# A change to a kernel

A Trainium2 kernel in raw Bass. Each change is traced through the code before it is run; then its result is given, and at the end why.

## The inputs

From the reference program:

~~~python
kernel_name = 'mk_seq_preln_d1_jaxref_r8_e315f4'
~~~

The reference program's inputs, by name, type and shape:

~~~text
L0_attn_x: float32 [1, 2048, 128]
L0_attn_W_in: float32 [576, 128]
L0_attn_dw_weight: float32 [256, 4]
L0_attn_dw_bias: float32 [256]
L0_attn_W_bc: float32 [4096, 256]
L0_attn_W_out: float32 [128, 256]
L0_attn_skip: float32 [256]
L0_attn_A_log: float32 [32, 32]
L0_attn_dt_bias: float32 [32]
L0_ffn_W1: float32 [512, 128]
L0_ffn_b1: float32 [512]
L0_ffn_W2: float32 [128, 512]
L0_ffn_b2: float32 [128]
L0_ffn_scale: float32 []
~~~

## The kernel

This version passes the check below. Parts that the changes do not touch are left out, as marked.

~~~python
from contextlib import ExitStack
import numpy as np
import concourse.bass as bass
from concourse import mybir
F32 = mybir.dt.float32
BF16 = mybir.dt.bfloat16
ALU = mybir.AluOpType
ACT = mybir.ActivationFunctionType
P = 128
T = 2048
DM = 128
DI = 256
NH = 32
NS = 32
DH = DI // NH
KC = 4
FF = 512
L = 32
TB = 256
NB = T // TB
CH = TB // L
G = NH // 4
GC = G * CH
HG = GC // 2
TT = T // P
NQ = 4
U = G * TB
LN_EPS = 1e-5
NORM_EPS = 1e-8
DT_MIN, DT_MAX, K_MAX = 1e-4, 0.1, 0.5
FG = 4
FT = T // FG
def mixer_kernel(nc, a):
    with ExitStack() as ctx:
        def sb(name, shape, dt=F32):
            return ctx.enter_context(nc.sbuf_tensor(name, shape, dt))
        def sem(name):
            return ctx.enter_context(nc.semaphore(name))
        w_in = sb("w_in", [P, 2 * DI + 2 * NH])
# ... lines 40 to 56 left out
        xnT = sb("xnT", [P, T])
# ... lines 58 to 60 left out
        raw = sb("raw", [P, NQ, GC, L])
# ... lines 62 to 65 left out
        pd = sb("pd", [P, GC, L + 1])
        pi = sb("pi", [P, GC, L + 1])
# ... lines 68 to 70 left out
        Z = sb("Z", [P, 2, GC, L + 1])
        S = sb("S", [P, 2, GC, L + 1])
        E = sb("E", [P, 2, GC, L])
        C = sb("C", [P, 2, GC, L])
        VR = sb("VR", [P, 2, TB + KC - 1])
        V = sb("V", [P, 2, TB])
        GS = sb("GS", [P, 2, TB])
        YG = sb("YG", [P, 2, TB])
# ... lines 79 to 81 left out
        VT = YG[:, :, :].rearrange("p a (c l) -> p a c l", l=L)
# ... lines 83 to 89 left out
            "p (k g d) -> p k g d", k=2, g=G) for i in range(3))
        conv = raw_flat[:, 1, 1408:1920].rearrange("p (h t) -> p h t", h=2)
        kin = raw_flat[:, 2, 0:1024].rearrange("p (c k g d) -> p c k g d", c=CH, k=2, g=G)
        hist = raw_flat[:, 3, 0:1024].rearrange("p (c k g d) -> p c k g d", c=CH, k=2, g=G)
        st = [carry] + [hist[:, c] for c in range(1, CH)] + [carry]
        GM = raw[:, 0]
        ET = raw[:, 2:4]
        sq = C[:, 0].rearrange("p a b -> p (a b)").rearrange("p (k c) -> p k c", k=2)
        xT4 = raw[:, 0].rearrange("p a b -> p (a b)")
        xres = raw[:, 2].rearrange("p a b -> p (a b)")
        xsplit = [raw[:, 1].rearrange("p a b -> p (a b)").bitcast(BF16)[:, T * k:T * k + T] for k in range(2)]
        xsplit.append(raw[:, 3].rearrange("p a b -> p (a b)").bitcast(BF16)[:, 0:T])
        xin = E[:, 0].rearrange("p a b -> p (a b)").rearrange("p (i d) -> p i d", d=DM)
# ... lines 103 to 115 left out
        ps = ctx.enter_context(nc.psum_tensor("ps", [P, 8, 512], F32))
        psf = ps[:, :, :].rearrange("p b c -> p (b c)")
        def slot(gh):
            return psf[:, 1024 * gh:1024 * gh + 1024]
        def slot3(gh):
            return slot(gh).rearrange("p (a l) -> p a l", l=L)
# ... lines 122 to 131 left out
        d_out = sem("d_out")
        pd_ready = sem("pd_ready")
# ... lines 134 to 139 left out
        val_mm = sem("val_mm")
        vr_ready = sem("vr_ready")
# ... lines 142 to 151 left out
        rt_step = sem("rt_step")
        rt3_ready = sem("rt3_ready")
        r_mm = sem("r_mm")
        normed = sem("normed")
        ec = sem("ec")
        ec_pool = sem("ec_pool")
# ... lines 158 to 163 left out
        gm_ready = sem("gm_ready")
        k_mm = sem("k_mm")
# ... lines 166 to 181 left out
        o_mm = sem("o_mm")
        o_step = sem("o_step")
        stored = sem("stored")
        REC = 2 * 2 * L
        EC = 22
        RT = 15
        ORDER = ((0, 0), (1, 0), (0, 1), (1, 1), (2, 0), (3, 0), (2, 1), (3, 1))
        PRO_XN = 2 * TT + 2 + 1
        PRO_EXP = 2 * TT + 2 + TT + 3
        PRO_PAR = PRO_EXP + 21
        PRO_SPLIT = PRO_PAR + 4
        PRO_ACT = 1 + 4 + 3 + 4
        FV_XN = 4 + TT
# ... lines 195 to 198 left out
        NLOAD = len(loads) + 7
        @block.sync
        def _(sp):
            sp.dma_start(xin, a["x"].rearrange("(i p) d -> p i d", p=P)).then_inc(x_loaded, 16)
            for dst, src in loads:
                full = dst[:, :] if len(dst.shape) == 2 else dst[:, :, :]
                sp.dma_start(full, src).then_inc(w_loaded, 16)
            sp.dma_start(dt_bias[:, :], a["dt_bias"].partition_broadcast(P)).then_inc(w_loaded, 16)
            for r in range(0, P, NH):
                sp.dma_start(a_exp[r:r + 32, :], a["A_log"]).then_inc(w_loaded, 16)
            for half in range(2):
                sp.dma_start(w_bc[:, half, :], a["w_bc"][half]).then_inc(w_loaded, 16)
            xtiles = a["x"].rearrange("(b i p) d -> b p i d", i=2, p=P)
            x4_dram = a["x4"]
            sp.wait_ge(pro_act, PRO_ACT)
            sp.dma_start(x4_dram, xT4).then_inc(x4_stored, 16)
            sp.wait_ge(x4_stored, 16)
            x4_blocks = x4_dram.rearrange("p (b t) -> b p t", t=TB)
            for k in range(3):
                if k == 0:
                    sp.wait_ge(pro, PRO_SPLIT)
                sp.dma_start(a["x4b"][NH * k:NH * k + NH, :], xsplit[k][0:NH, :]).then_inc(x4_stored, 16)
            sp.wait_ge(x4_stored, 64)
            x4b_blocks = a["x4b"].rearrange("p (b t) -> b p t", t=TB)
            def block_rows(b):
                sp.dma_start(x4[:, :], x4_blocks[b]).then_inc(x4_ready, 16)
                sp.dma_start(x4b[:, :], x4b_blocks[b]).then_inc(x4_ready, 16)
                sp.wait_ge(x_loaded, 16)
                sp.wait_ge(x1_ready, b + 1)
                sp.dma_start(xt[:, :, :], xtiles[b]).then_inc(xt_loaded, 16)
            block_rows(0)
            with sp.Fori(1, NB) as b:
                sp.wait_ge(x4_stored, 64)
                sp.wait_ge(rt_step, RT * b)
                block_rows(b)
            sp.wait_ge(w_mm, 8 * NB)
            sp.dma_start(w1, a["w1"]).then_inc(ffn_w, 16)
            sp.dma_start(w2, a["w2"]).then_inc(ffn_w, 16)
            sp.dma_start(b2b, a["b2"].partition_broadcast(P)).then_inc(ffn_w, 16)
            sp.dma_start(b1, a["b1"]).then_inc(ffn_w, 16)
            sp.dma_start(scale, a["scale"].partition_broadcast(P)).then_inc(ffn_w, 16)
            sp.wait_ge(fv, FV_XN)
            sp.dma_start(lt[0:1, :].rearrange("o (t d) -> o t d", d=DM), xn2[1:17, 0, :]).then_inc(lt_moved, 16)
            yd = a["y"].rearrange("(i p) d -> p i d", p=P)
            for f in range(FG):
                sp.wait_ge(o_step, 2 * (f + 1))
                sp.dma_start(yd[:, 4 * f:4 * f + 4, :], yout[:, 4 * f:4 * f + 4, :]).then_inc(stored, 16)
            sp.wait_ge(stored, 16 * FG)
        @block.tensor
        def _(pe):
            def d_rows(b):
                pe.wait_ge(x4_ready, 32 * b + 32)
                pe.wait_ge(normed, 8 * b)
                for gh in range(2):
                    for g4 in range(4):
                        g = 4 * gh + g4
                        mm = pe.matmul(slot(gh)[:, TB * g4:TB * g4 + TB], coef[:, P * g:P * g + P], x4[:, :],
                                       start=True, stop=True)
                    mm.then_inc(coef_mm, 1)
            def dt_rows(b):
                for gh in range(2):
                    pe.wait_ge(d_out, 2 * b + gh + 1)
                    for g4 in range(4):
                        g = 4 * gh + g4
                        mm = pe.matmul(slot(gh)[:, TB * g4:TB * g4 + TB], sel3[:, P * g:P * g + P], x4b[:, :],
                                       start=True, stop=True)
                    mm.then_inc(coef_mm, 1)
            def value_gate(b):
                pe.wait_ge(gm_ready, 8 * b)
                for k in range(2):
                    for half in range(2):
                        col = DI * k + P * half
                        mm = pe.matmul(ps[:, 6 + k, TB * half:TB * half + TB], w_in[:, col:col + P],
                                       xnT[:, bass.ts(b, TB)], start=True, stop=True)
                    mm.then_inc(val_mm, 1)
            def bc_products(b):
                def sums(k):
                    q, gh = k // 2, k % 2
                    pe.wait_ge(sq_ready, 8 * b + k + 1)
                    for g4 in range(4):
                        g = 4 * gh + g4
                        mm = pe.matmul(ps[32 * q:32 * q + 32, 4, 0:TB], band[:, 28 - 4 * g:60 - 4 * g],
                                       sq[:, k % 2, TB * g4:TB * g4 + TB], start=(g == 0), stop=(g == G - 1))
                    mm.then_inc(nrm_mm, 1)
                pe.wait_ge(v_ready, 2 * b + 2)
                pe.wait_ge(coef_used, 10 * b + 10)
                pe.wait_ge(yg_step, 3 * b)
                for k in range(8):
                    q, gh = k // 2, k % 2
                    if k >= 2:
                        pe.wait_ge(raw_ready, 8 * b + k - 1)
                    for g4 in range(4):
                        col = (q * G + 4 * gh + g4) * P
                        for half in range(2):
                            mm = pe.matmul(slot(gh)[:, TB * g4:TB * g4 + TB], w_bc[:, half, col:col + P],
                                           V[:, half, :], start=(half == 0), stop=(half == 1))
                    mm.then_inc(w_mm, 1)
                    if k >= 1:
                        sums(k - 1)
                sums(7)
            def scales(b):
                pe.wait_ge(raw_ready, 8 * b + 8)
                for k, (q, gh) in enumerate(ORDER):
                    if k in (0, 4):
                        pe.wait_ge(rt3_ready, 8 * b + k + 4)
                        pe.wait_ge(rt_step, RT * b + (8 if k == 0 else RT))
                    if k >= 2:
                        pe.wait_ge(normed, 8 * b + k - 1)
                    for g4 in range(4):
                        g = 4 * gh + g4
                        mm = pe.matmul(slot(k % 2)[:, TB * g4:TB * g4 + TB], sel3[:, P * g:P * g + P], rt3[:, q, :],
                                       start=True, stop=True)
                    mm.then_inc(r_mm, 1)
            def scores(b, gh, between=lambda: None):
                pe.wait_ge(ec, EC * b + 11 * gh + 11)
                pe.wait_ge(ec_pool, 6 * b + 3 * gh + 3)
                pe.wait_ge(kraw_ready, 2 * b + gh + 1)
                if gh == 0:
                    pe.wait_ge(x1_ready, b + 1)
                    pe.wait_ge(vr_ready, b + 1)
                    pe.wait_ge(gate_ready, b + 1)
                else:
                    pe.wait_ge(gm_ready, 8 * b + 4)
                pe.sem_inc(begun, 1)
                for m in range(HG // 4):
                    if m == 2:
                        between()
                    for r in range(4):
                        for comp in range(2):
                            for j in range(4):
                                bank = (j + r) % 4
                                gc = HG * gh + (HG // 4) * bank + m
                                rows = slice(32 * j, 32 * j + 32)
                                mm = pe.matmul(ps[rows, 4 + bank, L * m:L * m + L], E[rows, comp, gc, :],
                                               C[rows, comp, gc, :], start=(comp == 0), stop=(comp == 1))
                mm.then_inc(g_mm, 1)
            def chunk_inputs(b, gh):
                pe.wait_ge(et_ready, 4 * b + 2 * gh + 2)
                pe.wait_ge(ub_ready, 32 * b + 32)
                if gh == 0:
                    pe.wait_ge(root, 2 * b + 2)
                else:
                    pe.wait_ge(gm_ready, 8 * b + 4)
                pe.sem_inc(begun, 1)
                for c in range(CH):
                    for comp in range(2):
                        for g4 in range(4):
                            gc = (4 * gh + g4) * CH + c
                            col = 4 * DH * (2 * c + comp)
                            mm = pe.matmul(ps[32 * g4:32 * g4 + 32, 4, col:col + 4 * DH], ET[:, comp, gc, :],
                                           ub[:, gc, :], start=True, stop=True)
                mm.then_inc(k_mm, 1)
            def outputs(b):
                pe.wait_ge(gm_ready, 8 * b + 8)
                for c in range(CH):
                    pe.wait_ge(vb_ready, 32 * b + 4 * c + 5)
                    for g in range(G):
                        gc = g * CH + c
                        out = ps[32 * (g % 4):32 * (g % 4) + 32, 4, (g // 4) * TB + c * L:(g // 4) * TB + c * L + L]
                        pe.matmul(out, ub[:, gc, :], GM[:, gc, :], start=True, stop=False)
                        pe.matmul(out, vb[:, c % 2, 0, g, :], C[:, 0, gc, :], start=False, stop=False)
                        mm = pe.matmul(out, vb[:, c % 2, 1, g, :], C[:, 1, gc, :], start=False, stop=True)
                    mm.then_inc(y_mm, 1)
                pe.wait_ge(yg_step, 3 * b + 3)
                for i in range(2):
                    for half in range(2):
                        mm = pe.matmul(ps[:, 5, DM * i:DM * i + DM], YG[:, half, P * i:P * i + P], w_out[:, half, :],
                                       start=(half == 0), stop=(half == 1))
                mm.then_inc(out_mm, 1)
            pe.wait_ge(w_loaded, 16 * NLOAD)
            for i in range(TT):
                pe.wait_ge(pro, PRO_XN + i)
                pe.transpose(psf[:, DM * i:DM * i + DM], xin[:, i, :], ident[:, :]).then_inc(pro_pe, 1)
            for i in range(TT):
                pe.wait_ge(pro_act, 1 + i // 4 + 1)
                mm = pe.matmul(psf[:, 2048 + 64 * i:2048 + 64 * i + 64], xnT[:, P * i:P * i + P],
                               w_in[:, 2 * DI:], start=True, stop=True)
            mm.then_inc(pro_pe, 1)
            pe.wait_ge(pro, PRO_PAR)
            for i in range(TT):
                mm = pe.transpose(psf[:, P * i:P * i + P], par[:, i].rearrange("p k h -> p (k h)"), ident[:, :])
            mm.then_inc(pro_pe, 1)
            pe.wait_ge(pro_act, PRO_ACT)
            d_rows(0)
            dt_rows(0)
            value_gate(0)
            bc_products(0)
            scales(0)
            with pe.Fori(1, NB) as b:
                chunk_inputs(b - 1, 0)
                d_rows(b)
                scores(b - 1, 0, lambda: dt_rows(b))
                chunk_inputs(b - 1, 1)
                scores(b - 1, 1)
                value_gate(b)
                outputs(b - 1)
                bc_products(b)
                scales(b)
            for gh in range(2):
                chunk_inputs(NB - 1, gh)
                scores(NB - 1, gh)
            outputs(NB - 1)
            for i in range(TT):
                pe.wait_ge(fv, 4 + i + 1)
                pe.transpose(psf[:, DM * i:DM * i + DM], xn2[:, i, :], ident[:, :]).then_inc(fp, 1)
            pe.wait_ge(lt_moved, 16)
            pe.wait_ge(x1_ready, NB + 1)
            def token(t, lo=0, n=DM, step=1):
                return lt[0:1, (t - 1) * DM + lo:(t - 1) * DM + lo + (n - 1) * step + 1:step]
            for r in range(4):
                pe.matmul(ps[:, 4, DM * r:DM * r + DM], token(2 + 2 * r), token(1 + 2 * r), start=True, stop=True)
            for q in range(4):
                for r in range(4):
                    mm = pe.matmul(ps[:, 5, DM * q + 32 * r:DM * q + 32 * r + 32], token(10 + 2 * r),
                                   token(9 + 2 * r, q, 32, 4), start=True, stop=True)
            mm.then_inc(fp, 1)
            def hidden(f):
                for hb in range(4):
                    pe.wait_ge(fa, f + 2)
                    pe.wait_ge(fv, FV_XN + 3)
                    k = 4 * f + hb
                    if k >= 2:
                        pe.wait_ge(h_ready, k - 1)
                    pe.matmul(ps[:, 6 + k % 2, :], w1[:, P * hb:P * hb + P], xn2T[:, FT * f:FT * f + FT],
                              start=True, stop=True).then_inc(h_mm, 1)
            def back(f):
                pe.wait_ge(h_ready, 4 * f + 4)
                if f >= 2:
                    pe.wait_ge(o_step, 2 * f - 3)
                for i in range(4):
                    for hb in range(4):
                        mm = pe.matmul(ps[:, 4 + f % 2, DM * i:DM * i + DM], hT[:, f % 2, hb, P * i:P * i + P],
                                       w2[:, hb, :], start=(hb == 0), stop=(hb == 3))
                mm.then_inc(o_mm, 1)
# ... lines 433 to 438 left out
        def _(act):
            def d_copies(b):
                for gh in range(2):
                    act.wait_ge(coef_mm, 4 * b + gh + 1)
                    if gh == 0:
                        act.wait_ge(rec_a, REC * b)
                    act.activation(bt[:, HG * gh:HG * gh + HG, 1:], slot3(gh), ACT.Copy).then_inc(d_out, 1)
            def inverse_products(b):
                act.wait_ge(pd_ready, b + 1)
                act.activation(bt[:, :, 1:], pd[:, :, 1:], ACT.Ln).then_inc(ln_ready, 1)
                act.wait_ge(ln_ready, b + 1)
                act.activation(pi[:, :, 1:], bt[:, :, 1:], ACT.Exp, scale=-1.0).then_inc(pi_ready, 1)
            def values(b, gh, j):
                if gh == 0 and j == 0:
                    act.wait_ge(ub_zero, 1)
                    act.wait_ge(vt_ready, b + 1)
                for g4 in range(4):
                    gc = (4 * gh + g4) * CH
                    act.activation(ub[32 * j:32 * j + 32, gc:gc + CH, DH * j:DH * j + DH],
                                   VT[32 * g4:32 * g4 + 32, gh, :, DH * j:DH * j + DH],
                                   ACT.Copy).then_inc(ub_ready, 1)
            def front(b):
                act.wait_ge(val_mm, 2 * b + 1)
                act.wait_ge(tail_ready, b + 1)
                act.activation(VR[:, :, KC - 1:], ps[:, 6, :].rearrange("p (h t) -> p h t", h=2),
                               ACT.Copy).then_inc(vr_ready, 1)
                act.wait_ge(conv_step, 8 * b + 8)
                act.wait_ge(yg_step, 3 * b)
                for half in range(2):
                    act.activation(V[:, half, :], conv[:, half, :], ACT.Silu,
                                   bias=conv_b[:, half:half + 1]).then_inc(v_ready, 1)
                act.wait_ge(val_mm, 2 * b + 2)
                act.activation(GS[:, :, :], ps[:, 7, :].rearrange("p (h t) -> p h t", h=2),
                               ACT.Silu).then_inc(gate_ready, 1)
                for k in range(8):
                    q, gh = k // 2, k % 2
                    act.wait_ge(w_mm, 8 * b + k + 1)
                    if k >= 2:
                        act.wait_ge(nrm_mm, 8 * b + k - 1)
                    if k == 2:
                        act.wait_ge(st_ready, 16 * b + 1)
                    act.activation(sq[:, k % 2, :], slot(gh), ACT.Square).then_inc(sq_ready, 1)
                    act.activation(raw[:, q, HG * gh:HG * gh + HG, :], slot3(gh), ACT.Copy).then_inc(raw_ready, 1)
                    values(b, k // 4, k % 4)
                    if k == 4:
                        roots(b, 0)
                    if k == 6:
                        scale_moves(b, 0)
                roots(b, 1)
                scale_moves(b, 1)
            def roots(b, part):
                act.wait_ge(nrm_mm, 8 * b + 4 * part + 4)
                rows = slice(64 * part, 64 * part + 64)
                act.activation(rt[rows, :], ps[rows, 4, 0:TB], ACT.Sqrt).then_inc(root, 1)
            def scale_moves(b, part):
                for k, src in enumerate((rt_hi, rt_mid)):
                    act.wait_ge(rt_step, RT * b + 8 * part + (4, 6)[k] - part)
                    for q in (2 * part, 2 * part + 1):
                        act.activation(rt3[NH * k:NH * k + NH, q, :], src[NH * q:NH * q + NH, :],
                                       ACT.Copy).then_inc(rt3_ready, 1)
            def input_copy(b, gh):
                act.wait_ge(k_mm, 2 * b + gh + 1)
                act.wait_ge(ec, EC * b + 11 * gh + 11)
                act.activation(kraw[gh], ps[:, 4, :].rearrange("p (a m) -> p a m", m=4 * DH),
                               ACT.Copy).then_inc(kraw_ready, 1)
            def input_moves(b, gh):
                act.wait_ge(kraw_ready, 2 * b + gh + 1)
                for j in range(4):
                    for g4 in range(4):
                        act.activation(kin[32 * j:32 * j + 32, :, :, 4 * gh + g4, :].rearrange("p c k d -> p (c k) d"),
                                       kraw[gh][32 * g4:32 * g4 + 32, :, DH * j:DH * j + DH],
                                       ACT.Copy).then_inc(kin_ready, 1)
            def spread_states(b):
                for c in range(CH):
                    act.wait_ge(st_ready, 16 * b + 2 * c + 1)
                    if c >= 2:
                        act.wait_ge(y_mm, 8 * b + c - 1)
                    for j in range(4):
                        rows = slice(32 * j, 32 * j + 32)
                        act.activation(vb[rows, c % 2, :, :, DH * j:DH * j + DH], st[c][rows],
                                       ACT.Copy).then_inc(vb_ready, 1)
            act.wait_ge(pro, 2 * TT + 1)
            act.activation(ln_rstd[:, :], ln_mv[:, :, 1], ACT.Sqrt).then_inc(pro_act, 1)
            for k in range(4):
                act.wait_ge(pro_pe, 4 * k + 4)
                act.activation(xnT[:, 512 * k:512 * k + 512], ps[:, k, :], ACT.Copy).then_inc(pro_act, 1)
            act.wait_ge(w_loaded, 16 * NLOAD)
            act.wait_ge(pro, PRO_EXP)
            act.activation(tmpf[:, 0:2], tmpf[:, 2:4], ACT.Exp).then_inc(pro_act, 1)
            act.activation(a_exp[:, :], a_exp[:, :], ACT.Exp).then_inc(pro_act, 1)
            act.activation(a_ch[:, :], a_ch[:, :], ACT.Exp).then_inc(pro_act, 1)
            act.wait_ge(pro_pe, TT + 2)
            for k in range(4):
                act.activation(xT4[:, 512 * k:512 * k + 512], ps[:, k, :], ACT.Copy).then_inc(pro_act, 1)
            d_copies(0)
            inverse_products(0)
            front(0)
            with act.Fori(1, NB) as b:
                input_copy(b - 1, 0)
                input_moves(b - 1, 0)
                d_copies(b)
                input_copy(b - 1, 1)
                inverse_products(b)
                spread_states(b - 1)
                front(b)
            input_copy(NB - 1, 0)
            input_moves(NB - 1, 0)
            input_copy(NB - 1, 1)
            spread_states(NB - 1)
            act.wait_ge(fv, 2)
            act.activation(ln_rstd[:, :], ln_mv[:, :, 1], ACT.Sqrt).then_inc(fa, 1)
            for k in range(FG):
                act.wait_ge(fp, 4 * k + 4)
                act.activation(xn2T[:, 512 * k:512 * k + 512], ps[:, k, :], ACT.Copy).then_inc(fa, 1)
            for k in range(4 * FG):
                f, hb = k // 4, k % 4
# ... lines 555 to 557 left out
                act.activation(hT[:, f % 2, hb, :], ps[:, 6 + k % 2, :], ACT.Gelu,
                               bias=b1[:, hb:hb + 1]).then_inc(h_ready, 1)
        @block.gpsimd
        def _(pool):
            def sums(b, gh):
                r = slice(HG * gh, HG * gh + HG)
                pool.wait_ge(ec, EC * b + 11 * gh + 4)
                pool.tensor_tensor(E[:, 1, r], C[:, 0, r], E[:, 1, r], ALU.subtract).then_inc(ec_pool, 1)
                pool.wait_ge(ec, EC * b + 11 * gh + 6)
                pool.tensor_tensor(E[:, 0, r], E[:, 0, r], C[:, 1, r], ALU.subtract).then_inc(ec_pool, 1)
                pool.wait_ge(ec, EC * b + 11 * gh + 9)
                pool.tensor_tensor(C[:, 0, r], C[:, 0, r], raw[:, 0, r], ALU.add).then_inc(ec_pool, 1)
            def states(b):
                pool.wait_ge(kin_ready, 32 * b + 32)
                pool.wait_ge(psi_ready, 2 * b + 2)
                for c in range(CH):
                    pool.wait_ge(st_ready, 16 * b + 2 * c + 1)
                    pool.tensor_tensor(st_t[:, :], st[c][:, :], kin[:, c], ALU.add).then_inc(st_step, 1)
                    pool.wait_ge(st_step, 24 * b + 3 * c + 1)
                    for i, dst in enumerate((st_z, st_s)):
                        m = psi_end[:, i, :, :, c].unsqueeze(3).broadcast_to([P, 2, G, DH])
                        pool.tensor_tensor(dst[:, :], st_t[:, :], m, ALU.mult).then_inc(st_step, 1)
                    if c == CH - 1:
                        pool.wait_ge(vb_ready, 32 * b + 5)
                    for i, src in enumerate((st_z, st_s)):
                        pool.wait_ge(st_step, 24 * b + 3 * c + 2 + i)
                        pool.tensor_tensor(st[c + 1][:, i], src[:, 0], src[:, 1], ALU.add).then_inc(st_ready, 1)
            pool.memset(ub[:, :, :], 0.0).then_inc(ub_zero, 1)
            pool.memset(bt[:, :, 0:1], 0.0).then_inc(zeroed, 1)
            pool.memset(VR[:, :, 0:KC - 1], 0.0).then_inc(zeroed, 1)
            pool.memset(carry[:, :], 0.0).then_inc(st_ready, 1)
            pool.memset(vb[:, :], 0.0).then_inc(vb_ready, 1)
            pool.memset(Z[:, 0, :, 0:1], 1.0).then_inc(zeroed, 1)
            pool.memset(Z[:, 1, :, 0:1], 0.0).then_inc(zeroed, 1)
            pool.memset(S[:, 0, :, 0:1], 0.0).then_inc(zeroed, 1)
            pool.memset(S[:, 1, :, 0:1], 1.0).then_inc(zeroed, 1)
            pool.memset(one[:, :], 1.0).then_inc(zeroed, 1)
            pool.wait_ge(zeroed, 7)
            pool.wait_ge(pro_act, PRO_ACT)
            for gh in range(2):
                sums(0, gh)
            with pool.Fori(1, NB) as b:
                states(b - 1)
                for gh in range(2):
                    sums(b, gh)
            states(NB - 1)
        @block.vector
        def _(dve):
            def input_moves(b):
                dve.wait_ge(kraw_ready, 2 * b + 2)
                for j in range(4):
                    for g4 in range(4):
                        dve.tensor_copy(kin[32 * j:32 * j + 32, :, :, 4 + g4, :].rearrange("p c k d -> p (c k) d"),
                                        kraw[1][32 * g4:32 * g4 + 32, :, DH * j:DH * j + DH]).then_inc(kin_ready, 1)
            def coefficients(b, mask=lambda b: None):
                dve.wait_ge(d_out, 2 * b + 2)
                dve.tensor_tensor_scan(pd[:, :, :].rearrange("p a l -> p (a l)"), bt[:, :, :].rearrange("p a l -> p (a l)"),
                                       one[:, 0:1].broadcast_to([P, GC * (L + 1)]), 1.0, ALU.mult, ALU.max
                                       ).then_inc(pd_ready, 1)
                dve.wait_ge(pd_ready, b + 1)
                for g in range(G):
                    r = slice(CH * g, CH * g + CH)
                    if g % 4 == 0:
                        dve.wait_ge(coef_mm, 4 * b + 3 + g // 4)
                    dve.scalar_tensor_tensor(out=alpha[:, r], in0=slot3(g // 4)[:, CH * (g % 4):CH * (g % 4) + CH],
                                             scalar=a_ch[:, g:g + 1], in1=pd[:, r, 0:L], op0=ALU.mult,
                                             op1=ALU.mult).then_inc(coef_used, 1)
                mask(b)
                dve.wait_ge(pi_ready, b + 1)
                dve.tensor_tensor(bt[:, :, 1:], pd[:, :, 1:], pi[:, :, 1:], ALU.mult).then_inc(newton, 1)
                dve.wait_ge(newton, 2 * b + 1)
                dve.scalar_tensor_tensor(out=pi[:, :, 1:], in0=bt[:, :, 1:], scalar=2.0, in1=pi[:, :, 1:],
                                         op0=ALU.subtract, op1=ALU.mult, reverse0=True).then_inc(newton, 1)
                dve.wait_ge(newton, 2 * b + 2)
                for gh in range(2):
                    r = slice(HG * gh, HG * gh + HG)
                    dve.tensor_tensor(bt[:, r, 1:], slot3(gh), pi[:, r, 1:], ALU.mult).then_inc(coef_used, 1)
            def recursion(b, between):
                dve.wait_ge(coef_used, 10 * b + 10)
                for k in range(L):
                    if k in between:
                        between[k](b)
                    for i, (coefs, src, dst) in enumerate(((alpha[:, :, k], S[:, :, :, k], Z),
                                                           (bt[:, :, k + 1], Z[:, :, :, k + 1], S))):
                        n = 4 * k + 2 * i
                        for gh in range(2):
                            r = slice(HG * gh, HG * gh + HG)
                            if n:
                                dve.wait_ge(rec_a, REC * b + n - 2 + gh + 1)
                            m = coefs[:, r].unsqueeze(1).broadcast_to([P, 2, HG])
                            dve.tensor_tensor(rec_t[:, gh], m, src[:, :, r], ALU.mult).then_inc(rec_m, 1)
                        for gh in range(2):
                            r = slice(HG * gh, HG * gh + HG)
                            dve.wait_ge(rec_m, REC * b + n + gh + 1)
                            dve.tensor_tensor(dst[:, :, r, k + 1], dst[:, :, r, k], rec_t[:, gh],
                                              ALU.add if i else ALU.subtract).then_inc(rec_a, 1)
            def convolution(b):
                dve.wait_ge(vr_ready, b + 1)
                for half in range(2):
                    dve.tensor_scalar(conv[:, half, :], VR[:, half, 0:TB], conv_w[:, half, 0:1], None,
                                      ALU.mult).then_inc(conv_step, 1)
                for k in range(1, KC):
                    for half in range(2):
                        dve.wait_ge(conv_step, 8 * b + 2 * (k - 1) + half + 1)
                        dve.scalar_tensor_tensor(out=conv[:, half, :], in0=VR[:, half, k:k + TB],
                                                 scalar=conv_w[:, half, k:k + 1], in1=conv[:, half, :],
                                                 op0=ALU.mult, op1=ALU.add).then_inc(conv_step, 1)
                dve.wait_ge(conv_step, 8 * b + 8)
                dve.tensor_copy(VR[:, :, 0:KC - 1], VR[:, :, TB:]).then_inc(tail_ready, 1)
            def turn_values(b):
                dve.wait_ge(v_ready, 2 * b + 2)
                dve.transpose(VT[:, :].rearrange("p a b c -> p (a b c)"),
                              V[:, :, :].rearrange("p a b -> p (a b)")).then_inc(vt_ready, 1)
            def row_scales(b, part):
                dve.wait_ge(root, 2 * b + part + 1)
                rows = slice(64 * part, 64 * part + 64)
                n = RT * b + 8 * part
                dve.tensor_scalar(rt[rows, :], rt[rows, :], NORM_EPS, None, ALU.add).then_inc(rt_step, 1)
                dve.wait_ge(rt_step, n + 1)
                dve.reciprocal(rt[rows, :], rt[rows, :]).then_inc(rt_step, 1)
                dve.wait_ge(rt_step, n + 2)
                if part == 0:
                    dve.wait_ge(x4_ready, 32 * b + 32)
                    dve.tensor_tensor(rt[rows, :], rt[rows, :], x4[rows, :], ALU.mult).then_inc(rt_step, 1)
                    dve.wait_ge(rt_step, n + 3)
                    dve.wait_ge(tail_ready, b + 2)
                    dve.wait_ge(st_ready, 16 * b + 1)
                n += 3 - part
                dve.tensor_copy(rt_hi[rows], rt[rows, :]).then_inc(rt_step, 1)
                dve.wait_ge(rt_step, n + 1)
                dve.tensor_tensor(rt[rows, :], rt[rows, :], rt_hi[rows], ALU.subtract).then_inc(rt_step, 1)
                dve.wait_ge(rt_step, n + 2)
                dve.tensor_copy(rt_mid[rows], rt[rows, :]).then_inc(rt_step, 1)
                dve.wait_ge(rt_step, n + 3)
                for q in (2 * part, 2 * part + 1):
                    qr = slice(NH * q, NH * q + NH)
                    dve.tensor_tensor(rt3[2 * NH:3 * NH, q, :], rt[qr, :], rt_mid[qr], ALU.subtract).then_inc(rt_step, 1)
            def normed_slots(b, k0, k1):
                for k in range(k0, k1):
                    q, gh = ORDER[k]
                    r = slice(HG * gh, HG * gh + HG)
                    dve.wait_ge(r_mm, 8 * b + k + 1)
                    dve.tensor_tensor(raw[:, q, r], raw[:, q, r], slot3(k % 2), ALU.mult).then_inc(normed, 1)
            def chunk_operands(b, gh):
                r = slice(HG * gh, HG * gh + HG)
                normed_slots(b, 4 + 2 * gh, 6 + 2 * gh)
                n, m = EC * b + 11 * gh, 6 * b + 3 * gh
                def step(out, x, y, op=ALU.mult, after=0):
                    if after:
                        dve.wait_ge(ec, n + after)
                    dve.tensor_tensor(out, x, y, op).then_inc(ec, 1)
                bz, bx, cz, cx = (raw[:, q, r] for q in range(4))
                p, q_, s_r, s_w = Z[:, 0, r, 1:], Z[:, 1, r, 1:], S[:, 0, r], S[:, 1, r]
                if gh == 0:
                    dve.wait_ge(rec_a, REC * b + REC)
                dve.wait_ge(normed, 8 * b + 2 * gh + 6)
                step(bz, bz, pd[:, r, 0:L])
                step(cz, cz, pi[:, r, 1:])
                step(C[:, 0, r], bx, p)
                step(E[:, 1, r], bz, s_r[:, :, 0:L], after=1)
                step(C[:, 1, r], bx, q_)
                step(E[:, 0, r], bz, s_w[:, :, 0:L])
                step(raw[:, 0, r], cx, s_r[:, :, 1:], after=6)
                step(raw[:, 1, r], cx, s_w[:, :, 1:])
                dve.wait_ge(ec_pool, m + 1)
                step(C[:, 0, r], cz, p, after=2)
                dve.wait_ge(ec_pool, m + 2)
                step(C[:, 1, r], cz, q_)
                for comp in (1, 0):
                    dve.wait_ge(ec, n + 10)
                    dve.transpose(ET[:, comp, r].rearrange("p a l -> p (a l)"),
                                  E[:, comp, r].rearrange("p a l -> p (a l)")).then_inc(et_ready, 1)
                step(C[:, 1, r], C[:, 1, r], raw[:, 1, r], ALU.add, after=10)
                if gh == 1:
                    dve.wait_ge(st_ready, 16 * b + 1)
                    pe2 = psi_end[:, :].rearrange("p i k g c -> p i k (g c)")
                    dve.tensor_tensor(pe2[:, 0], Z[:, :, :, L], pi[:, :, L].unsqueeze(1).broadcast_to([P, 2, GC]),
                                      ALU.mult).then_inc(psi_ready, 1)
                    dve.tensor_copy(pe2[:, 1], S[:, :, :, L]).then_inc(psi_ready, 1)
            def mask_scores(b, gh):
                dve.wait_ge(g_mm, 2 * b + gh + 1)
                for i in range(4):
                    gc = HG * gh + 8 * i
                    dve.tensor_tensor(GM[:, gc:gc + 8, :], ps[:, 4 + i, 0:256].rearrange("p (a l) -> p a l", l=L),
                                      causal[:, :].unsqueeze(1).broadcast_to([P, 8, L]), ALU.mult).then_inc(gm_ready, 1)
            def gated(b):
                dve.wait_ge(y_mm, 8 * b + 8)
                for half in range(2):
                    dve.scalar_tensor_tensor(out=YG[:, half, :], in0=V[:, half, :], scalar=skip[:, half:half + 1],
                                             in1=ps[:, 4, TB * half:TB * half + TB], op0=ALU.mult,
                                             op1=ALU.add).then_inc(yg_step, 1)
                dve.wait_ge(yg_step, 3 * b + 2)
                dve.tensor_tensor(YG[:, :, :], YG[:, :, :], GS[:, :, :], ALU.mult).then_inc(yg_step, 1)
            def residual(b):
                dve.wait_ge(out_mm, b + 1)
                dve.wait_ge(xt_loaded, 16 * b + 16)
                dve.tensor_tensor(xnT[:, bass.ts(b, TB)], ps[:, 5, 0:TB], xt[:, :, :].rearrange("p i d -> p (i d)"),
                                  ALU.add).then_inc(x1_ready, 1)
            count = [0]
            def link(ins):
                count[0] += 1
                ins.then_inc(pro, 1)
                dve.wait_ge(pro, count[0])
# ... lines 761 to 815 left out
            link(dve.tensor_tensor(xres[0:NH, :], xT4[0:NH, :], xsplit[0][0:NH, :], ALU.subtract))
            link(dve.tensor_copy(xsplit[1][0:NH, :], xres[0:NH, :]))
            link(dve.tensor_tensor(xsplit[2][0:NH, :], xres[0:NH, :], xsplit[1][0:NH, :], ALU.subtract))
            dve.wait_ge(zeroed, 7)
            dve.tensor_copy(VR[:, :, 0:KC - 1], VR[:, :, 0:KC - 1]).then_inc(tail_ready, 1)
            dve.sem_inc(x1_ready, 1)
            own = {17: convolution, 25: turn_values, 31: lambda b: row_scales(b, 0)}
            last = {2: lambda b: input_moves(b - 1), 9: lambda b: mask_scores(b - 1, 1), 20: lambda b: gated(b - 1),
                    23: lambda b: residual(b - 1)}
            coefficients(0)
            recursion(0, own)
            row_scales(0, 1)
            normed_slots(0, 0, 4)
            for gh in range(2):
                chunk_operands(0, gh)
            with dve.Fori(1, NB) as b:
                coefficients(b, lambda b: mask_scores(b - 1, 0))
                recursion(b, {**own, **last})
                row_scales(b, 1)
                normed_slots(b, 0, 4)
                for gh in range(2):
                    chunk_operands(b, gh)
            mask_scores(NB - 1, 0)
            input_moves(NB - 1)
            mask_scores(NB - 1, 1)
            gated(NB - 1)
            residual(NB - 1)
            dve.wait_ge(x1_ready, NB + 1)
            for i in range(TT):
                ins = dve.bn_stats(ln_stats[:, i, :], x1[:, i, :])
# ... lines 846 to 849 left out
            dve.wait_ge(pro, PRO_SPLIT + 2 * TT)
            dve.tensor_scalar(ln_mv[:, :, 1], ln_mv[:, :, 1], LN_EPS, None, ALU.add).then_inc(fv, 2)
            dve.wait_ge(fa, 1)
            dve.reciprocal(ln_rstd[:, :], ln_rstd[:, :]).then_inc(fv, 2)
# ... lines 854 to 869 left out
_SHAPES = {"x": (T, DM), "w_in": (DM, 2 * DI + 2 * NH), "w_bc": (2, P, NQ * NH * NS), "w_out": (P, 2, DM),
# ... lines 871 to 873 left out
def kernel(**inputs):
# ... lines 875 to 881 left out
    def halves(v):
        return v.reshape((2, P) + v.shape[1:]).swapaxes(0, 1)
# ... lines 884 to 900 left out
    for name, shape in _SHAPES.items():
# ... lines 902 to 904 left out
        args[name] = nc.dram_tensor(f"in_{name}", shape, F32, kind="ExternalInput").ap()
    args["x4"] = nc.dram_tensor("x4_scratch", (P, T), F32, kind="Internal").ap()
    args["x4b"] = nc.dram_tensor("x4b_scratch", (3 * NH, T), BF16, kind="Internal").ap()
    args["y"] = nc.dram_tensor("out_y", (T, DM), F32, kind="ExternalOutput").ap()
# ... lines 909 to 912 left out
~~~

## The check

Each version is built for the chip and then run in the instruction-level simulator with its race detector on. The run must end, and the outputs must be finite and agree with the reference within bounds. A version can fail by a data race, a semaphore race, a deadlock, NaN or inf, wrong values, a read of memory that it has not written, or a refusal by the build. The simulator fills memory that was never written with NaN and refuses most reads of bytes that still belong to an earlier tile. The race detector takes semaphore waits and drains, with what follows from them, as order. Queue order serves between TensorE's matmuls and transposes, except in the row-tile case below; on another engine it does not order a compute instruction's write after an earlier compute instruction's read, whatever the distance. It also counts as data races, when nothing orders them, two engines on one PSUM bank and 32-partition quadrant, reads included; two matmuls from different row tiles of one tiling mode into one bank and quadrant; and two Pool instructions in which different Q7 cores both read or both write the same 16 partitions, the cores being counted from each operand's start partition. A wait on an engine's compute instruction covers its earlier compute instructions. Most reads of SBUF or PSUM bytes last written under another tensor's name are refused, padding included.

## Change 1, to the kernel above

~~~diff
--- before.py
+++ after.py
@@ -93,7 +93,7 @@
         hist = raw_flat[:, 3, 0:1024].rearrange("p (c k g d) -> p c k g d", c=CH, k=2, g=G)
         st = [carry] + [hist[:, c] for c in range(1, CH)] + [carry]
         GM = raw[:, 0]
-        ET = raw[:, 2:4]
+        ET = raw[:, 0:2]
         sq = C[:, 0].rearrange("p a b -> p (a b)").rearrange("p (k c) -> p k c", k=2)
         xT4 = raw[:, 0].rearrange("p a b -> p (a b)")
         xres = raw[:, 2].rearrange("p a b -> p (a b)")
@@ -185,7 +185,7 @@
         REC = 2 * 2 * L
         EC = 22
         RT = 15
-        ORDER = ((0, 0), (1, 0), (0, 1), (1, 1), (2, 0), (3, 0), (2, 1), (3, 1))
+        ORDER = tuple((q, gh) for gh in range(2) for q in range(4))
         PRO_XN = 2 * TT + 2 + 1
         PRO_EXP = 2 * TT + 2 + TT + 3
         PRO_PAR = PRO_EXP + 21
@@ -263,14 +263,16 @@
                         mm = pe.matmul(slot(gh)[:, TB * g4:TB * g4 + TB], sel3[:, P * g:P * g + P], x4b[:, :],
                                        start=True, stop=True)
                     mm.then_inc(coef_mm, 1)
-            def value_gate(b):
-                pe.wait_ge(gm_ready, 8 * b)
-                for k in range(2):
-                    for half in range(2):
-                        col = DI * k + P * half
-                        mm = pe.matmul(ps[:, 6 + k, TB * half:TB * half + TB], w_in[:, col:col + P],
-                                       xnT[:, bass.ts(b, TB)], start=True, stop=True)
-                    mm.then_inc(val_mm, 1)
+            def value_gate(b, k):
+                if k or isinstance(b, int) and b == 0:
+                    pe.wait_ge(gm_ready, 8 * b)
+                else:
+                    pe.wait_ge(vr_ready, b)
+                for half in range(2):
+                    col = DI * k + P * half
+                    mm = pe.matmul(ps[:, 6 + k, TB * half:TB * half + TB], w_in[:, col:col + P],
+                                   xnT[:, bass.ts(b, TB)], start=True, stop=True)
+                mm.then_inc(val_mm, 1)
             def bc_products(b):
                 def sums(k):
                     q, gh = k // 2, k % 2
@@ -296,12 +298,14 @@
                     if k >= 1:
                         sums(k - 1)
                 sums(7)
-            def scales(b):
+            def scales(b, between):
                 pe.wait_ge(raw_ready, 8 * b + 8)
                 for k, (q, gh) in enumerate(ORDER):
-                    if k in (0, 4):
-                        pe.wait_ge(rt3_ready, 8 * b + k + 4)
+                    if k in (0, 2):
+                        pe.wait_ge(rt3_ready, 8 * b + 2 * k + 4)
                         pe.wait_ge(rt_step, RT * b + (8 if k == 0 else RT))
+                    if k == 6:
+                        between()
                     if k >= 2:
                         pe.wait_ge(normed, 8 * b + k - 1)
                     for g4 in range(4):
@@ -309,20 +313,21 @@
                         mm = pe.matmul(slot(k % 2)[:, TB * g4:TB * g4 + TB], sel3[:, P * g:P * g + P], rt3[:, q, :],
                                        start=True, stop=True)
                     mm.then_inc(r_mm, 1)
-            def scores(b, gh, between=lambda: None):
+            def scores(b, gh, between={}):
+                nxt = b + 2 if not isinstance(b, int) or b + 1 < NB else NB
                 pe.wait_ge(ec, EC * b + 11 * gh + 11)
                 pe.wait_ge(ec_pool, 6 * b + 3 * gh + 3)
                 pe.wait_ge(kraw_ready, 2 * b + gh + 1)
                 if gh == 0:
                     pe.wait_ge(x1_ready, b + 1)
-                    pe.wait_ge(vr_ready, b + 1)
+                    pe.wait_ge(vr_ready, nxt)
                     pe.wait_ge(gate_ready, b + 1)
                 else:
                     pe.wait_ge(gm_ready, 8 * b + 4)
                 pe.sem_inc(begun, 1)
                 for m in range(HG // 4):
-                    if m == 2:
-                        between()
+                    if m in between:
+                        between[m](b + 1)
                     for r in range(4):
                         for comp in range(2):
                             for j in range(4):
@@ -359,6 +364,7 @@
                         pe.matmul(out, vb[:, c % 2, 0, g, :], C[:, 0, gc, :], start=False, stop=False)
                         mm = pe.matmul(out, vb[:, c % 2, 1, g, :], C[:, 1, gc, :], start=False, stop=True)
                     mm.then_inc(y_mm, 1)
+            def projection(b):
                 pe.wait_ge(yg_step, 3 * b + 3)
                 for i in range(2):
                     for half in range(2):
@@ -379,25 +385,37 @@
                 mm = pe.transpose(psf[:, P * i:P * i + P], par[:, i].rearrange("p k h -> p (k h)"), ident[:, :])
             mm.then_inc(pro_pe, 1)
             pe.wait_ge(pro_act, PRO_ACT)
+            def early(b):
+                chunk_inputs(b, 0)
+                value_gate(b + 1, 0)
             d_rows(0)
             dt_rows(0)
-            value_gate(0)
+            value_gate(0, 0)
+            value_gate(0, 1)
             bc_products(0)
-            scales(0)
-            with pe.Fori(1, NB) as b:
-                chunk_inputs(b - 1, 0)
-                d_rows(b)
-                scores(b - 1, 0, lambda: dt_rows(b))
+            scales(0, lambda: early(0))
+            with pe.Fori(1, NB - 1) as b:
+                scores(b - 1, 0, {3: d_rows, 5: dt_rows})
                 chunk_inputs(b - 1, 1)
                 scores(b - 1, 1)
-                value_gate(b)
                 outputs(b - 1)
+                value_gate(b, 1)
+                projection(b - 1)
                 bc_products(b)
-                scales(b)
-            for gh in range(2):
-                chunk_inputs(NB - 1, gh)
-                scores(NB - 1, gh)
+                scales(b, lambda: early(b))
+            scores(NB - 2, 0, {3: d_rows, 5: dt_rows})
+            chunk_inputs(NB - 2, 1)
+            scores(NB - 2, 1)
+            outputs(NB - 2)
+            value_gate(NB - 1, 1)
+            projection(NB - 2)
+            bc_products(NB - 1)
+            scales(NB - 1, lambda: chunk_inputs(NB - 1, 0))
+            scores(NB - 1, 0)
+            chunk_inputs(NB - 1, 1)
+            scores(NB - 1, 1)
             outputs(NB - 1)
+            projection(NB - 1)
             for i in range(TT):
                 pe.wait_ge(fv, 4 + i + 1)
                 pe.transpose(psf[:, DM * i:DM * i + DM], xn2[:, i, :], ident[:, :]).then_inc(fp, 1)
@@ -457,11 +475,14 @@
                     act.activation(ub[32 * j:32 * j + 32, gc:gc + CH, DH * j:DH * j + DH],
                                    VT[32 * g4:32 * g4 + 32, gh, :, DH * j:DH * j + DH],
                                    ACT.Copy).then_inc(ub_ready, 1)
-            def front(b):
+            def values_out(b):
                 act.wait_ge(val_mm, 2 * b + 1)
                 act.wait_ge(tail_ready, b + 1)
+                if not isinstance(b, int):
+                    act.wait_ge(rt_step, RT * b)
                 act.activation(VR[:, :, KC - 1:], ps[:, 6, :].rearrange("p (h t) -> p h t", h=2),
                                ACT.Copy).then_inc(vr_ready, 1)
+            def front(b):
                 act.wait_ge(conv_step, 8 * b + 8)
                 act.wait_ge(yg_step, 3 * b)
                 for half in range(2):
@@ -532,13 +553,15 @@
                 act.activation(xT4[:, 512 * k:512 * k + 512], ps[:, k, :], ACT.Copy).then_inc(pro_act, 1)
             d_copies(0)
             inverse_products(0)
+            values_out(0)
             front(0)
             with act.Fori(1, NB) as b:
+                values_out(b)
                 input_copy(b - 1, 0)
                 input_moves(b - 1, 0)
                 d_copies(b)
+                inverse_products(b)
                 input_copy(b - 1, 1)
-                inverse_products(b)
                 spread_states(b - 1)
                 front(b)
             input_copy(NB - 1, 0)
@@ -561,12 +584,12 @@
         def _(pool):
             def sums(b, gh):
                 r = slice(HG * gh, HG * gh + HG)
-                pool.wait_ge(ec, EC * b + 11 * gh + 4)
+                pool.wait_ge(ec, EC * b + 11 * gh + 3)
                 pool.tensor_tensor(E[:, 1, r], C[:, 0, r], E[:, 1, r], ALU.subtract).then_inc(ec_pool, 1)
-                pool.wait_ge(ec, EC * b + 11 * gh + 6)
+                pool.wait_ge(ec, EC * b + 11 * gh + 5)
                 pool.tensor_tensor(E[:, 0, r], E[:, 0, r], C[:, 1, r], ALU.subtract).then_inc(ec_pool, 1)
                 pool.wait_ge(ec, EC * b + 11 * gh + 9)
-                pool.tensor_tensor(C[:, 0, r], C[:, 0, r], raw[:, 0, r], ALU.add).then_inc(ec_pool, 1)
+                pool.tensor_tensor(C[:, 0, r], C[:, 0, r], pd[:, r, 0:L], ALU.add).then_inc(ec_pool, 1)
             def states(b):
                 pool.wait_ge(kin_ready, 32 * b + 32)
                 pool.wait_ge(psi_ready, 2 * b + 2)
@@ -653,6 +676,8 @@
                                               ALU.add if i else ALU.subtract).then_inc(rec_a, 1)
             def convolution(b):
                 dve.wait_ge(vr_ready, b + 1)
+                if not isinstance(b, int):
+                    dve.wait_ge(k_mm, 2 * b)
                 for half in range(2):
                     dve.tensor_scalar(conv[:, half, :], VR[:, half, 0:TB], conv_w[:, half, 0:1], None,
                                       ALU.mult).then_inc(conv_step, 1)
@@ -700,7 +725,9 @@
                     dve.tensor_tensor(raw[:, q, r], raw[:, q, r], slot3(k % 2), ALU.mult).then_inc(normed, 1)
             def chunk_operands(b, gh):
                 r = slice(HG * gh, HG * gh + HG)
-                normed_slots(b, 4 + 2 * gh, 6 + 2 * gh)
+                normed_slots(b, 4 * gh, 4 * gh + 2)
+                if gh == 0:
+                    row_scales(b, 1)
                 n, m = EC * b + 11 * gh, 6 * b + 3 * gh
                 def step(out, x, y, op=ALU.mult, after=0):
                     if after:
@@ -710,24 +737,25 @@
                 p, q_, s_r, s_w = Z[:, 0, r, 1:], Z[:, 1, r, 1:], S[:, 0, r], S[:, 1, r]
                 if gh == 0:
                     dve.wait_ge(rec_a, REC * b + REC)
-                dve.wait_ge(normed, 8 * b + 2 * gh + 6)
+                dve.wait_ge(normed, 8 * b + 4 * gh + 2)
                 step(bz, bz, pd[:, r, 0:L])
-                step(cz, cz, pi[:, r, 1:])
                 step(C[:, 0, r], bx, p)
                 step(E[:, 1, r], bz, s_r[:, :, 0:L], after=1)
                 step(C[:, 1, r], bx, q_)
                 step(E[:, 0, r], bz, s_w[:, :, 0:L])
-                step(raw[:, 0, r], cx, s_r[:, :, 1:], after=6)
-                step(raw[:, 1, r], cx, s_w[:, :, 1:])
-                dve.wait_ge(ec_pool, m + 1)
-                step(C[:, 0, r], cz, p, after=2)
-                dve.wait_ge(ec_pool, m + 2)
-                step(C[:, 1, r], cz, q_)
+                normed_slots(b, 4 * gh + 2, 4 * gh + 4)
+                dve.wait_ge(normed, 8 * b + 4 * gh + 4)
+                step(pd[:, r, 0:L], cx, s_r[:, :, 1:], after=1)
+                step(cz, cz, pi[:, r, 1:])
                 for comp in (1, 0):
-                    dve.wait_ge(ec, n + 10)
+                    dve.wait_ge(ec, n + 5)
+                    dve.wait_ge(ec_pool, m + 2 - comp)
                     dve.transpose(ET[:, comp, r].rearrange("p a l -> p (a l)"),
                                   E[:, comp, r].rearrange("p a l -> p (a l)")).then_inc(et_ready, 1)
-                step(C[:, 1, r], C[:, 1, r], raw[:, 1, r], ALU.add, after=10)
+                step(pi[:, r, 0:L], cx, s_w[:, :, 1:], after=7)
+                step(C[:, 0, r], cz, p)
+                step(C[:, 1, r], cz, q_)
+                step(C[:, 1, r], C[:, 1, r], pi[:, r, 0:L], ALU.add, after=10)
                 if gh == 1:
                     dve.wait_ge(st_ready, 16 * b + 1)
                     pe2 = psi_end[:, :].rearrange("p i k g c -> p i k (g c)")
@@ -819,20 +847,16 @@
             dve.wait_ge(zeroed, 7)
             dve.tensor_copy(VR[:, :, 0:KC - 1], VR[:, :, 0:KC - 1]).then_inc(tail_ready, 1)
             dve.sem_inc(x1_ready, 1)
-            own = {17: convolution, 25: turn_values, 31: lambda b: row_scales(b, 0)}
-            last = {2: lambda b: input_moves(b - 1), 9: lambda b: mask_scores(b - 1, 1), 20: lambda b: gated(b - 1),
-                    23: lambda b: residual(b - 1)}
+            own = {7: convolution, 25: turn_values, 31: lambda b: row_scales(b, 0)}
+            last = {2: lambda b: input_moves(b - 1), 11: lambda b: mask_scores(b - 1, 1), 21: lambda b: gated(b - 1),
+                    24: lambda b: residual(b - 1)}
             coefficients(0)
             recursion(0, own)
-            row_scales(0, 1)
-            normed_slots(0, 0, 4)
             for gh in range(2):
                 chunk_operands(0, gh)
             with dve.Fori(1, NB) as b:
                 coefficients(b, lambda b: mask_scores(b - 1, 0))
                 recursion(b, {**own, **last})
-                row_scales(b, 1)
-                normed_slots(b, 0, 4)
                 for gh in range(2):
                     chunk_operands(b, gh)
             mask_scores(NB - 1, 0)
~~~

### Trace

**Step 1. Hunks in order.**
- `ET` moves from `raw[:, 2:4]` to `raw[:, 0:2]`.
- `ORDER` becomes gh-major.
- `value_gate(b, k)` is split by bank (6 and 7), and k=0 waits on `vr_ready`.
- `scales` takes `rt3_ready`/`rt_step` waits at k=0 and k=2, and calls `between` at k=6.
- `scores` waits `vr_ready >= nxt` and runs `d_rows` at m=3 and `dt_rows` at m=5.
- `outputs` loses its projection, now `projection`. The PE program uses `early` and peels the last block.
- ACT: `values_out` leaves `front` and gains a `rt_step` wait; `inverse_products(b)` moves ahead of `input_copy(b-1,1)`.
- Pool: the `ec` thresholds become 3, 5, 9, and the third sum reads `pd[:, r, 0:L]`.
- DVE: `convolution` waits `k_mm`; `chunk_operands` is reordered with scratch in `pd` and `pi`; the recursion slots move.

**Step 2. ET over raw 0 and 1.** Each raw row has 64*32 = 2048 words, and gh takes 1024 of them. ET comp 0 overlays bz and comp 1 overlays bx. bz is read by ec steps 3 and 5, bx by steps 2 and 4. The transposes follow `dve.wait_ge(ec, n + 5)`, which closes the overwrite. They read E[1] after `ec_pool` m+1 and E[0] after m+2, as `m + 2 - comp` gives. GM overwrites ET comp 0 only after `g_mm`, and the PE issues `chunk_inputs(b, gh)` before that `scores`; the Trainium skill's TensorE page states that matmuls complete in program order. Closed.

**Step 3. conv at k=7.** conv is raw 1 words 1408:1920, inside ET comp 1 of gh=1. Its last readers are the matmuls of `chunk_inputs(b-1, 1)`, and `dve.wait_ge(k_mm, 2 * b)` covers both halves. kraw's placement is left out and is not guessed; its copy waits on the half's `k_mm` and on ec 11 of that half. kin covers raw 2 words 0:1024, which is cz of gh=0; its last reader is step 10, below that ec 11. No fault in the printed places.

**Step 4. ORDER and scales.** For gh=0, slots k=0..3 are q=0..3. k=0 needs `rt3_ready` 8b+4 and `rt_step` 15b+8; k=2 needs 8b+8 and 15b+15. DVE runs `normed_slots(b,0,2)`, then `row_scales(b,1)`, then slots 2 and 3. Part 0 increments `rt_step` 8 times and part 1 seven times, 15 in all. At k=6 `early` waits `et_ready` 4b+2, which DVE reaches with four r_mm slots already issued. Could gh=1 starve? Its first slots, k=4 and 5, precede `early`. No cycle.

**Step 5. Bank 6.** `value_gate(1, 0)` takes the else branch and waits `vr_ready` 1. In `early(b)` it waits b+1, so the previous copy out of bank 6 is over. The preceding scores in bank 6 were masked before `value_gate(b, 1)`, which waits `gm_ready` 8b on the same PE. In the loop, `scores(b-1, 0)` gets nxt = b+1, which `values_out(b)` supplies. The tail gives nxt = 8 for blocks 6 and 7, equal to the total. Bank 7 is gated by `gm_ready`. Closed.

**Step 6. values_out.** Is the VR write ordered if `rt_hi`/`rt_mid` share it? Their definitions are left out. DVE uses end by `rt_step` RT*b. ACT's `scale_moves` reads reach `rt3_ready`, the PE waits for 8b at k=2 of the previous scales, and `val_mm` returns that to ACT. Ordered either way.

**Step 7. Cycle check in the loop.** ACT gives `d_out`, which `dt_rows(b)` inside scores awaits. The scan gives `pd_ready`, then `inverse_products` runs. DVE's mask waits `g_mm` 2b-1, which needs only `d_out` and the first `kraw_ready`. `pi_ready` now precedes the second input copy. No deadlock.

**Step 8. ec numbering.** 1 bz, 2 C0, 3 E1, 4 C1, 5 E0, 6 pd, 7 cz, 8 pi, 9 C0, 10 C1, 11 C1. Pool's first sum needs 2 and 3 and waits 3; the second needs 4 and 5 and waits 5; the third needs 6 and 9 and waits 9. Step 9 overwrites C0 after m+1, and step 10 overwrites C1 after m+2, both waited at the transposes. `pi[:, r, 0:L]` is written after=7, past cz's read. psi reads `pi[:, :, L]`, index 32, outside 0:32. Values agree.

**Step 9. Who next writes pd after Pool reads it?** The reader is `pool.tensor_tensor(C[:, 0, r], C[:, 0, r], pd[:, r, 0:L], ALU.add)`. The writer is the next block's `dve.tensor_tensor_scan(pd[:, :, :]...)`, which writes both halves. Take block 0 to block 1. Pool's gh=1 third sum raises `ec_pool` to 6. DVE after step 9 of gh=1 does steps 10, 11 and psi, waiting on `ec`, and on `st_ready` 1, met by the initial memset. Its `ec_pool` waits reach only m+2 = 5. Then `coefficients(1)` waits `d_out` 4.

**Step 10. Can `d_out` 4 carry the order?** It comes from ACT `d_copies(1)`, which waits `coef_mm` 5 and 6 and `rec_a` 128. ACT before that holds `values_out(1)`, `input_copy(0,0)` and `input_moves(0,0)`, with waits on `val_mm`, `tail_ready`, `rt_step`, `k_mm` 1, ec 11 and `kraw_ready`; none is on `ec_pool`. `coef_mm` 5 and 6 come from `d_rows(1)` at m=3 of `scores(0, 0)`. That PE path waited `ec_pool` 3, the gh=0 count. `d_rows` adds `x4_ready` 64, fed by SP after `rt_step` 15, and `normed` 8. The wait for `ec_pool` 6 is in `scores(0, 1)`, issued after `dt_rows(1)`.

**Step 11. Other routes.** `st_ready` 17 would imply Pool passed its sums, but DVE asks for it in `row_scales(1, 0)`, at the end of the recursion. `g_mm` 1 is after the scan and needs only `ec_pool` 3. So gh=0 is ordered through `ec_pool` 3, while for gh=1 Pool's read of pd words and DVE's scan write are ordered by nothing. The middle trip b=4 is the same: 6*3+6 = 24 is unwaited, 21 is waited. Block 7 has no following scan. The old source, `raw[:, 0, r]`, was next overwritten by `mask_scores(b, 1)` after `g_mm` 2b+2, which does imply `ec_pool` 6b+6; moving to pd lost that cover.

**Step 12. Forecast.** Steps 2 to 8 leave no deadlock, wrong count or bank conflict in the printed lines. The missing order of step 11 occurs at every block boundary. Even if the timing lets Pool finish first, the detector counts waits and not distance, so a data race on `pd` between Pool and DVE is expected at the scan of block 1.

Verdict before the run: it fails with a data race (chance of passing: 6 in 100).

### Result

The version failed with a data race.

~~~text
RaceCondition: Single-core race (core 0)
WRITE(pd) without proper synchronization with prior op READ(pd) which is Pool instruction #21, but this WRITE is only synchronized with Pool instructions through #20.
Prior Instruction I-4193 :  PL TensorTensor wait:S[ec]>=20 out=[dt.float32@C_set+1024:[[4096, 128], [1, 1024]]] in=[dt.float32@C_set+1024:[[4096, 128], [1, 1024]], dt.float32@pd_set+1056:[[2112, 128], [33, 32], [1, 32]]] op=AluOpType.add  update:S[ec_pool]++1
Current Instruction I-5252 : DVE TensorScalarPtr wait:S[d_out]>=R[DVE_tmp_5249] out=[dt.float32@pd_set:[[2112, 128], [1, 2112]]] in=[dt.float32@bt_set:[[2112, 128], [1, 2112]], 1, dt.float32@one_set:[[1, 128], [0, 2112]]] op0=AluOpType.mult reverse0=False op1=AluOpType.max reverse1=False apply_transpose=False is_tensor_scalar_addr=False is_scalar_tensor_tensor=True is_tensor_tensor_scan=True negate_second_output=False  update:S[pd_ready]++1
~~~

## Trying a fix

Steps 9 to 11 found this. The message's READ of `pd_set+1056`, waiting `ec` 20, is Pool's third sum for gh=1 of block 0; the WRITE is the scan after `d_out`, synchronized only through Pool #20. A repair must supply `ec_pool` 6*b before the scan.

~~~diff
--- before.py
+++ after.py
@@ -635,4 +635,5 @@
             def coefficients(b, mask=lambda b: None):
                 dve.wait_ge(d_out, 2 * b + 2)
+                dve.wait_ge(ec_pool, 6 * b)
                 dve.tensor_tensor_scan(pd[:, :, :].rearrange("p a l -> p (a l)"), bt[:, :, :].rearrange("p a l -> p (a l)"),
                                        one[:, 0:1].broadcast_to([P, GC * (L + 1)]), 1.0, ALU.mult, ALU.max
~~~

Each block raises `ec_pool` six times, so 6*b covers both halves' third sums of every earlier block; at b=0 the wait is void. Pool needs only `ec` 20 of the previous block there, already issued by DVE, and its earlier `states` are finished, so no cycle arises. The `pi` scratch stays on DVE until `pd_ready` frees it for ACT. The remaining risk is a second fault in a left-out overlay of `kraw`, `rt3` or `rt_hi`. Chance of passing: 82 in 100.

The patched version passed the check.

The run bears out that the one wait closes the reported race and that no second fault shows in the check; the patched version was not run on a chip. The patch cures the fault and keeps the whole change, `pd` scratch included. It rules out only the overlap of the scan with Pool's last sum of the previous block, which was the fault itself. The forecast's remark on `kraw`, `rt3` and `rt_hi` was a guess at left-out lines, marked as a risk. The word "must" before the patch is too strict: the wait is one repair, and any other order from Pool's last sum to the scan would serve, as would a scratch buffer whose next writer is already ordered.

## Why change 1 failed

The deciding rule is in the check: only waits and drains, with what follows from them, order two engines. The Trainium skill's architecture page also calls unsynchronised access by independent engines a real hazard, so a chip could read overwritten `pd` (not run).

Before the change Pool read `raw[:, 0, r]`. Its gh=1 half was next overwritten by `mask_scores(b, 1)`, after a `g_mm` that implies `ec_pool` 6b+6.

The trace in hindsight. The forecast before the run was right. Steps 9 to 11 decided it, naming the very pair, half and block.

Step 7 is false where it says the `g_mm` wait "needs only `d_out` and the first `kraw_ready`". `scores(b-1, 0)` also waits on `ec`, `ec_pool`, `x1_ready`, `vr_ready` and `gate_ready`, and its `d_rows` on `x4_ready` and `normed`. No cycle follows.

Steps 3 and 6 touched left-out placements of `kraw`, `rt_hi` and `rt_mid`. The patched version's pass settles those doubts for the checker, with no second fault.

To carry over. When scratch read by another engine moves to a different buffer, find that buffer's next writer, here in the next loop trip, and check that waits, made by the writer's engine or passed on through other engines, order that write after the last such read in every half.
